# A change to a kernel

A Trainium2 kernel in Tile for eight cores. Each change is traced through the code before it is run; then its result is given, and at the end why.

## The kernel

This version passes the check below.

~~~python
import contextlib
import math
from concourse import bass, mybir
from concourse.libnrt import (PhysicalAddress, get_dma_mask_from_physical, logical_to_physical_core_id)
BF = mybir.dt.bfloat16
F32 = mybir.dt.float32
ALU = mybir.AluOpType
ACTF = mybir.ActivationFunctionType
ENG = mybir.EngineType
def input_shard_spec():
    return {}
def kernel(tc, ins, outs):
    nc = tc.nc
    out = outs[0]
    NB, NH, HD = 8, 16, 32
    SC = 1.0 / math.sqrt(HD)
    xall = ins["x"].rearrange("r (b p) d -> r p b d", p=128)
    call = ins["ctx_1024"].rearrange("r (b p) d -> r p b d", p=128)
    def xv(lo, hi, r):
        return xall[bass.ds(r, 1), :, lo:hi, :].rearrange("r p b d -> p (r b) d")
    def cv(lo, hi, r):
        return call[bass.ds(r, 1), :, lo:hi, :].rearrange("r p b d -> p (r b) d")
    wv = {n: ins["L0_xattn_W" + n].rearrange("(c p) m -> p c m", p=128) for n in "qkvo"}
    keysv = ins["L0_ffn_keys"].rearrange("e (c p) h -> p e c h", p=128)
    valsv = ins["L0_ffn_values"].rearrange("e p d -> p e d")
    pieces = [(b, 0, 512) for b in range(6)] + [(b, u, 256) for b in (6, 7) for u in (0, 256)]
    NP = len(pieces)
    stage = [nc.dram_tensor(f"stage{k}", [7, 128, w], BF) for k, (_, _, w) in enumerate(pieces)]
    stage.append(nc.dram_tensor("stagef", [7, 128, 1], F32))
    FULL = 128.0 * 128.0
    gdr = [nc.dram_tensor(f"gdr{c}", [16, 256], BF) for c in range(4)]
    with contextlib.ExitStack() as es:
        cst = es.enter_context(tc.sbuf_pool(name="cst", bufs=1))
        wk = es.enter_context(tc.sbuf_pool(name="wk", bufs=2))
        ps = es.enter_context(tc.psum_pool(name="ps", bufs=1))
        def k4(shape, name):
            return wk.tile(shape, BF, name=name, tag="k4", bufs=9)
        XT = cst.tile([128, NB, 512], BF, name="XT")
        xt = [XT[:, i, :] for i in range(NB)]
        xb = [cst.tile([128, 512], F32, name=f"xb{i}") for i in range(NB)]
        ctxt = [k4([128, 4, 512], f"ctx{i}") for i in range(2)]
        W = {n: k4([128, 4, 512], f"W{n}") for n in "kqv"}
        W["o"] = cst.tile([128, 4, 512], BF, name="Wo")
        keys = cst.tile([128, 16, 4, 128], BF, name="keys")
        vals = cst.tile([128, 16, 512], BF, name="vals")
        brow = cst.tile([8, 128], BF, name="brow")
        bo_bc = cst.tile([128, 512], BF, name="bo_bc")
        bv_bc = cst.tile([128, 512], BF, name="bv_bc")
        rs_bf = cst.tile([128, 1], BF, name="rs_bf")
        sel = cst.tile([16, 512], BF, name="sel")
        regions = contextlib.ExitStack()
        regions.enter_context(tc.manual_schedule(engines={ENG.PE, ENG.Activation, ENG.DVE, ENG.Pool, ENG.SP}))
        for arm in tc.SwitchCoreId([ENG.SP], n=128):
            r = arm.logical % 8
            nc.sync.dma_start(out=XT[:, 0:2], in_=xall[r, :, 0:2, :])
            nc.sync.dma_start(out=ctxt[0][:, 0:2], in_=call[r, :, 0:2, :])
        nc.scalar.dma_start(out=brow[4:8, :], in_=ins["L0_xattn_bk"].rearrange("(c p) -> c p", p=128))
        nc.scalar.dma_start(out=brow[0:4, :], in_=ins["L0_xattn_bq"].rearrange("(c p) -> c p", p=128))
        nc.sync.dma_start(out=W["k"][:], in_=wv["k"])
        nc.sync.dma_start(out=W["q"][:], in_=wv["q"])
        pid = nc.sync.partition_id()
        ident = cst.tile([128, 128], BF, name="ident")
        nc.gpsimd.memset(ident[:], 1.0)
        nc.gpsimd.affine_select(out=ident[:], in_=ident[:], pattern=[[-1, 128]], compare_op=ALU.is_equal, fill=0.0, base=0, channel_multiplier=1)
        nhalf = cst.tile([128, 1], F32, name="nhalf")
        nc.gpsimd.memset(nhalf[:], -0.5)
        nc.sync.dma_start(out=XT[:, 2:4], in_=xv(2, 4, pid))
        nc.sync.dma_start(out=ctxt[0][:, 2:4], in_=cv(2, 4, pid))
        nc.sync.dma_start(out=W["v"][:], in_=wv["v"])
        nc.sync.dma_start(out=XT[:, 4:8], in_=xv(4, 8, pid))
        nc.gpsimd.dma_start(out=bv_bc[:], in_=ins["L0_xattn_bv"][:].partition_broadcast(128))
        nc.gpsimd.dma_start(out=bo_bc[:], in_=ins["L0_xattn_bo"][:].partition_broadcast(128))
        nc.gpsimd.dma_start(out=sel[:], in_=ins["L0_ffn_expert_sel"][:, :])
        nc.gpsimd.dma_start(out=rs_bf[:], in_=ins["L0_ffn_route_scale"][:].partition_broadcast(128))
        nc.sync.dma_start(out=W["o"][:], in_=wv["o"])
        nc.sync.dma_start(out=ctxt[1][:], in_=cv(4, 8, pid))
        for q in range(2):
            nc.sync.dma_start(out=keys[:, 8 * q:8 * q + 8], in_=keysv[:, 8 * q:8 * q + 8])
        for q in range(2):
            nc.sync.dma_start(out=vals[:, 8 * q:8 * q + 8], in_=valsv[:, 8 * q:8 * q + 8])
        def fp(shape, dt=F32, name="f"):
            return ps.tile(shape, dt, name=name, tag="F", bufs=3)
        ap_ = fp
        Vt = [cst.tile([128, NH, HD + 1], BF, name=f"V{j}") for j in range(NB)]
        for j in range(NB):
            nc.gpsimd.memset(Vt[j][:, :, HD:HD + 1], 1.0)
        QT = [cst.tile([128, 1024], BF, name=f"QT{m}") for m in range(4)]
        KT = [cst.tile([128, 1024], BF, name=f"KT{m}") for m in range(4)]
        slow = []
        clock = [0]
        def chain(*items):
            t = clock[0]
            for d, fn in items:
                t += d
                slow.append((t, fn))
        poolq = []
        def pooled(d, fn):
            poolq.append((clock[0] + d, fn))
        def P(force=False):
            k = 0
            while k < len(poolq):
                if force or poolq[k][0] <= clock[0]:
                    poolq.pop(k)[1]()
                else:
                    k += 1
        def S(n):
            P()
            k = 0
            while n and k < len(slow):
                if slow[k][0] <= clock[0]:
                    slow.pop(k)[1]()
                    n -= 1
                else:
                    k += 1
        def drain(test):
            while not test():
                clock[0] += 1
                S(1)
        xns = {}
        def ln(key, src):
            st = wk.tile([128, 6], F32, name="st", bufs=6)
            mv = wk.tile([128, 2], F32, name="mv", bufs=6)
            rstd = wk.tile([128, 1], F32, name="rstd", bufs=6)
            def apply():
                xn = wk.tile([128, 512], BF, name="xn", bufs=5)
                nc.vector.tensor_scalar(out=xn[:], in0=src, scalar1=mv[:, 0:1], scalar2=rstd[:], op0=ALU.subtract, op1=ALU.mult)
                xns[key] = xn
            def power():
                nc.gpsimd.tensor_tensor(out=rstd[:], in0=rstd[:], in1=nhalf[:], op=ALU.pow)
            def eps():
                nc.vector.tensor_scalar(out=rstd[:], in0=mv[:, 1:2], scalar1=1e-5, scalar2=None, op0=ALU.add)
                power()
            chain((0, lambda: nc.vector.bn_stats(out=st[:], in_=src)),
                  (1, lambda: nc.vector.bn_aggr(out=mv[:], in_=st[:])),
                  (1, eps),
                  (4, apply))
        def ln_pair(i, d=0):
            st = wk.tile([128, 2, 6], F32, name="st2", bufs=3)
            mv = wk.tile([128, 2, 2], F32, name="mv2", bufs=3)
            rstd = wk.tile([128, 2, 1], F32, name="rstd2", bufs=3)
            def stats(u):
                nc.vector.bn_stats(out=st[:, u, :], in_=xt[i + u])
            def aggr(u):
                nc.vector.bn_aggr(out=mv[:, u, :], in_=st[:, u, :])
            def eps():
                nc.vector.tensor_scalar(out=rstd[:], in0=mv[:, :, 1:2], scalar1=1e-5, scalar2=None, op0=ALU.add)
                nc.gpsimd.tensor_tensor(out=rstd[:], in0=rstd[:], in1=nhalf[:].unsqueeze(1).to_broadcast([128, 2, 1]), op=ALU.pow)
            def apply(u):
                xn = wk.tile([128, 512], BF, name="xn", bufs=5)
                nc.vector.tensor_scalar(out=xn[:], in0=xt[i + u], scalar1=mv[:, u, 0:1], scalar2=rstd[:, u, :], op0=ALU.subtract, op1=ALU.mult)
                xns["x", i + u] = xn
            def fin():
                eps()
                for u in range(2):
                    lazy["x", i + u] = lambda u=u: apply(u)
            def early():
                for u in range(2):
                    if ("x", i + u) in lazy:
                        lazy.pop(("x", i + u))()
            ops = [lambda: stats(0), lambda: stats(1), lambda: aggr(0), lambda: aggr(1), fin]
            if d:
                chain(*((d if k == 0 else 0, o) for k, o in enumerate(ops)), (3, early))
            else:
                for o in ops:
                    o()
                chain((1, early))
        lazy = {}
        def xn_get(key):
            if key[0] == "x":
                drain(lambda: key in lazy or key in xns)
            if key in lazy:
                lazy.pop(key)()
            drain(lambda: key in xns)
            return xns.pop(key)
        def transp4(pt, src):
            for c in range(4):
                nc.tensor.transpose(pt[:, c, :], src[:, 128 * c:128 * c + 128], ident[:])
        bT = cst.tile([128, 8], F32, name="bT")
        def unit_tr(dst, src, eng):
            pt = fp([128, 4, 128], BF, "pt")
            transp4(pt, src)
            if eng == "a":
                return lambda: nc.scalar.copy(out=dst, in_=pt[:])
            return lambda: nc.vector.tensor_copy(out=dst, in_=pt[:])
        def unit_kq(T, w, bcol, src, q, m2, eng):
            p = fp([128, 2, 256])
            for u in range(2):
                m = 2 * m2 + u
                for c in range(4):
                    nc.tensor.matmul(p[:, u, :], W[w][:, c, 128 * m:128 * m + 128], src[:, c, :], start=(c == 0), stop=(c == 3))
            def ev():
                for u in range(2):
                    m = 2 * m2 + u
                    dst = T[m][:, 256 * q:256 * q + 256]
                    if eng == "a":
                        nc.scalar.activation(out=dst, in_=p[:, u, :], func=ACTF.Identity, bias=bT[:, bcol + m:bcol + m + 1])
                    else:
                        nc.vector.tensor_scalar(out=dst, in0=p[:, u, :], scalar1=bT[:, bcol + m:bcol + m + 1], scalar2=None, op0=ALU.add)
            return ev
        def unit_v(j):
            cT, b = cTq[j // 2], j % 2
            p = fp([128, 512])
            for c in range(4):
                nc.tensor.matmul(p[:], cT[:, c, 128 * b:128 * b + 128], W["v"][:, c, :], start=(c == 0), stop=(c == 3))
            return lambda: nc.vector.tensor_tensor(out=Vt[j][:, :, 0:HD], in0=p[:].rearrange("p (h d) -> p h d", d=HD), in1=bv_bc[:].rearrange("p (h d) -> p h d", d=HD), op=ALU.add)
        queue = []
        pend = []
        later = []
        def flush():
            while pend:
                pend.pop(0)()
        def F(n=1):
            for _ in range(n):
                clock[0] += 1
                if queue:
                    fn, dl = queue.pop(0)
                    if dl < 99:
                        flush()
                    ev = fn()
                    ls = list(later)
                    later.clear()
                    flush()
                    for f in ls:
                        f()
                    if ev is not None:
                        pend.append(ev)
                else:
                    flush()
                S(2)
        cTq = {}
        xTq = {}
        def tr_c(i, eng):
            if i % 2 == 0:
                cTq[i // 2] = wk.tile([128, 4, 256], BF, name="cT", bufs=3)
            return unit_tr(cTq[i // 2][:, :, 128 * (i % 2):128 * (i % 2) + 128], ctxt[i // 4][:, i % 4, :], eng)
        def tr_x(i, eng):
            if i % 2 == 0:
                xTq[i // 2] = wk.tile([128, 4, 256], BF, name="xT", bufs=2)
            return unit_tr(xTq[i // 2][:, :, 128 * (i % 2):128 * (i % 2) + 128], xn_get(("x", i)), eng)
        def put(fn, dl=99):
            queue.append((fn, dl))
        zero = cst.tile([128, 512], BF, name="zero")
        nc.vector.memset(zero[:], 0.0)
        dps = ps.tile([128, 8, HD + 1], F32, name="dps", tag="O", bufs=1)
        def warm(n):
            for _ in range(n):
                nc.tensor.matmul(dps[:].rearrange("p a b -> p (a b)"), zero[:, 0:128], zero[:, 0:264], start=True, stop=True)
        warm(16)
        ln_pair(0)
        for i in range(2):
            put(lambda i=i: tr_c(i, "a"))
        F(2)
        warm(9)
        pb = ap_([128, 8], BF, "pb")
        nc.tensor.transpose(pb[:], brow[:], ident[0:8, 0:8])
        flush()
        put(lambda: unit_kq(KT, "k", 4, cTq[0], 0, 0, "a"))
        put(lambda: tr_x(0, "v"))
        put(lambda: unit_kq(KT, "k", 4, cTq[0], 0, 1, "a"))
        put(lambda: (warm(4), tr_x(1, "v"), ln_pair(2))[1])
        nc.scalar.copy(out=bT[:], in_=pb[:])
        F(4)
        flush()
        warm(4)
        put(lambda: unit_kq(QT, "q", 0, xTq[0], 0, 0, "a"))
        F(1)
        flush()
        drain(lambda: not slow)
        selT = cst.tile([128, 4, 16], BF, name="selT")
        rs = cst.tile([128, 1], F32, name="rs")
        def unit_sel():
            psel = fp([128, 4, 16], BF, "psel")
            for c in range(4):
                nc.tensor.transpose(psel[:, c, :], sel[:, 128 * c:128 * c + 128], ident[0:16, 0:16])
            def ev():
                nc.vector.tensor_copy(out=selT[:], in_=psel[:])
                nc.vector.tensor_copy(out=rs[:], in_=rs_bf[:])
            return ev
        def add_xb(i):
            nc.gpsimd.tensor_tensor(out=xb[i][:], in0=xt[i], in1=bo_bc[:], op=ALU.add)
        def TX(i, e="v"):
            put(lambda: tr_x(i, e), 0)
        def TC(i, e="v"):
            put(lambda: tr_c(i, e), 0)
        def Q(q, m):
            put(lambda: unit_kq(QT, "q", 0, xTq[q], q, m, "v"), 0)
        def K(q, m):
            put(lambda: unit_kq(KT, "k", 4, cTq[q], q, m, "a"), 0)
        def V(j):
            put(lambda: unit_v(j), 0)
        put(lambda: unit_kq(QT, "q", 0, xTq[0], 0, 1, "a"), 0)
        TX(2, "a"), TX(3, "a"), V(0), Q(1, 0), V(1), Q(1, 1)
        TC(2), TC(3), K(1, 0), K(1, 1), V(2), TX(4)
        TX(5), Q(2, 0), Q(2, 1), TC(4), TC(5), put(unit_sel, 0), V(3)
        K(2, 0), K(2, 1), TX(6), TX(7), V(4)
        Q(3, 0), Q(3, 1), TC(6), TC(7), V(5)
        K(3, 0), K(3, 1), V(6), V(7)
        PT = {}
        def scores(j, g):
            if not 0 <= j < NB:
                return
            lo = 128 if j == 0 else 0
            hi = 256 if j == NB - 1 else 384
            q0 = 128 * (j - 1)
            s = ps.tile([128, 4, 512], F32, name="s", tag="S", bufs=1)
            for i in range(4):
                nc.tensor.matmul(s[:, i, lo:hi], KT[g][32 * i:32 * i + 32, 128 * j:128 * j + 128],
                                 QT[g][32 * i:32 * i + 32, q0 + lo:q0 + hi], start=True, stop=True,
                                 tile_position=(32 * i, 0))
            pt = wk.tile([128, 4, 384], BF, name="PT", bufs=15)
            nc.scalar.activation(out=pt[:, :, lo:hi], in_=s[:, :, lo:hi], func=ACTF.Exp, scale=SC)
            def masks():
                if j > 0:
                    nc.gpsimd.affine_select(out=pt[:, :, 0:128], in_=pt[:, :, 0:128], pattern=[[0, 4], [1, 128]], compare_op=ALU.is_ge, fill=0.0, base=0, channel_multiplier=-1)
                if j < NB - 1:
                    nc.gpsimd.affine_select(out=pt[:, :, 256:384], in_=pt[:, :, 256:384], pattern=[[0, 4], [-1, 128]], compare_op=ALU.is_ge, fill=0.0, base=0, channel_multiplier=1)
            pooled(2, masks)
            PT[j, g] = pt
        st = {}
        rcall = cst.tile([128, NB, NH], F32, name="rcall")
        def ok(b):
            return 0 <= b < NB
        def pv(b, h2):
            js = [j for j in (b - 1, b, b + 1) if ok(j)]
            o = ps.tile([128, 8, HD + 1], F32, name="o", tag="O", bufs=1)
            for k in range(8):
                h = 8 * h2 + k
                for j in js:
                    sl = 128 * (b - j + 1)
                    nc.tensor.matmul(o[:, k, :], PT[j, h // 4][:, h % 4, sl:sl + 128], Vt[j][:, h, :], start=(j == js[0]), stop=(j == js[-1]))
            st["o"] = o
        def norm(b, h2):
            o = st["o"]
            if h2 == 0:
                st["ao"] = wk.tile([128, 512], BF, name="ao", bufs=2)
            rc = rcall[:, b, 8 * h2:8 * h2 + 8].unsqueeze(2)
            nc.vector.reciprocal(out=rc, in_=o[:, :, HD:HD + 1])
            nc.vector.tensor_tensor(out=st["ao"][:, 256 * h2:256 * h2 + 256].rearrange("p (h d) -> p h d", d=HD), in0=o[:, :, 0:HD], in1=rc.to_broadcast([128, 8, HD]), op=ALU.mult)
        x2T = {}
        gT = {}
        gbc = {}
        lsd = {}
        def router(a, lg):
            c, u = divmod(a, 2)
            if u == 0:
                lsd[c] = wk.tile([128, 2, 16], F32, name="ls", bufs=2)
            ls = lsd[c]
            nc.vector.tensor_copy(out=ls[:, u, :], in_=lg[:])
            if u == 0:
                return
            ex = wk.tile([128, 2, 16], F32, name="ex", bufs=2)
            m8 = wk.tile([128, 2, 8], F32, name="m8", bufs=2)
            sg = wk.tile([128, 2, 16], F32, name="sg", bufs=2)
            gs = wk.tile([128, 2, 16], F32, name="gs", bufs=2)
            sm = wk.tile([128, 2, 1], F32, name="sm", bufs=2)
            gb = wk.tile([128, 2, 16], BF, name="gb", bufs=2)
            hold = {}
            def vmax(v):
                nc.vector.max(out=m8[:, v, :], in_=ls[:, v, :])
            def pick(v):
                nc.vector.scalar_tensor_tensor(out=gs[:, v, :], in0=ls[:, v, :], scalar=m8[:, v, 3:4], in1=sg[:, v, :], op0=ALU.is_ge, op1=ALU.mult, accum_out=sm[:, v, :])
            def gate(v):
                nc.vector.tensor_scalar(out=gb[:, v, :], in0=gs[:, v, :], scalar1=sm[:, v, :], scalar2=rs[:], op0=ALU.mult, op1=ALU.mult)
            def tr():
                pg = hold["pg"] = ap_([16, 2, 128], BF, "pg")
                for v in range(2):
                    nc.tensor.transpose(pg[:, v, :], gb[:, v, :], ident[:])
            def fin():
                nc.vector.tensor_copy(out=gT[c][:], in_=hold["pg"][:].rearrange("p a b -> p (a b)"))
                nc.sync.dma_start(out=gdr[c][:], in_=gT[c][:])
                gbc[c] = []
                for q in range(2):
                    t = k4([128, 8, 256], "gbc")
                    nc.sync.dma_start(out=t[:], in_=gdr[c][8 * q:8 * q + 8, :].partition_broadcast(128))
                    gbc[c].append(t)
                queue_ffn(c)
            nc.scalar.activation(out=ex[:], in_=ls[:], func=ACTF.Exp, scale=-1.0)
            chain((0, lambda: vmax(0)), (0, lambda: vmax(1)),
                  (0, lambda: nc.vector.tensor_scalar(out=ex[:], in0=ex[:], scalar1=1.0, scalar2=None, op0=ALU.add)),
                  (1, lambda: nc.vector.reciprocal(out=sg[:], in_=ex[:])),
                  (0, lambda: pick(0)), (0, lambda: pick(1)),
                  (1, lambda: nc.vector.tensor_scalar(out=sm[:], in0=sm[:], scalar1=1e-9, scalar2=None, op0=ALU.max)),
                  (0, lambda: nc.vector.reciprocal(out=sm[:], in_=sm[:])),
                  (0, lambda: gate(0)), (0, lambda: gate(1)),
                  (1, tr), (1, fin))
        cc = regions.enter_context(tc.collective(replica_groups=[list(range(8))], shared_outs=[s[:] for s in stage], sems=NP + 1))
        XL = cst.tile([128, 4, 256], BF, name="XL")
        flag = cst.tile([128, 1], F32, name="flag")
        frow = cst.tile([1, 8], F32, name="frow")
        nc.vector.memset(frow[:], FULL)
        ones = cst.tile([128, 128], BF, name="ones")
        nc.vector.memset(ones[:], 1.0)
        def src(c):
            return flag[:] if c == NP else xt[c] if c < 6 else XL[:, c - 6, :]
        def unit_flag():
            lo = wk.tile([128, NB, NH], F32, name="lo", bufs=1)
            cnt = wk.tile([128, 1], F32, name="cnt", bufs=1)
            cb = wk.tile([128, 1], BF, name="cb", bufs=1)
            nc.vector.tensor_scalar(out=lo[:], in0=rcall[:], scalar1=1e-30, scalar2=None, op0=ALU.is_ge)
            nc.vector.scalar_tensor_tensor(out=lo[:], in0=rcall[:], scalar=1e30, in1=lo[:], op0=ALU.is_le, op1=ALU.mult, accum_out=cnt[:])
            nc.vector.tensor_copy(out=cb[:], in_=cnt[:])
            def tr():
                pf = fp([128, 1], F32, "pf")
                nc.tensor.matmul(pf[:], ones[:], cb[:], start=True, stop=True)
                def ev():
                    nc.vector.tensor_copy(out=flag[:], in_=pf[:])
                    later.append(lambda: send(NP))
                    stores.append(NP)
                return ev
            queue.insert(min(3, len(queue)), (tr, 99))
        def send(c):
            for arm in tc.SwitchCoreId([ENG.Pool], n=128):
                lg = arm.logical
                r = lg % 8
                dst = logical_to_physical_core_id(lg - r, arm.node_id_4, trn_type="TRN2")
                me = arm.pa.phys
                if r != 0:
                    mask = get_dma_mask_from_physical(me, dst)
                    pa = PhysicalAddress.from_phys(dst)
                    cc.remote_dma(stage[c][r - 1], src(c), remote_sem=cc.sems[c], pid=pa.pnc, routing_id=pa.rid, dma_engine_mask=mask)
                else:
                    cc.wait_entry_barrier(synchronizes=[stage[c][:]])
                    n = sum(bin(get_dma_mask_from_physical(logical_to_physical_core_id(lg + q, arm.node_id_4, trn_type="TRN2"), me)).count("1") for q in range(1, 8))
                    cc.wait_inc(cc.sems[c], n, acquire=[stage[c][:]])
        def store(cs):
            with tc.If(pid == 0):
                for c in cs:
                    if c == NP:
                        nc.sync.dma_start(out=frow[0:1, 0:1], in_=flag[0:1, :])
                        nc.sync.dma_start(out=frow[0:1, 1:8], in_=stage[NP][:, 0:1, :].rearrange("q o z -> (o z) q"), allow_slow_non_contiguous=True)
                        continue
                    i, c0, w = pieces[c]
                    nc.sync.dma_start(out=out[0, 128 * i:128 * i + 128, c0:c0 + w], in_=src(c))
                    nc.sync.dma_start(out=out[1:8, 128 * i:128 * i + 128, c0:c0 + w], in_=stage[c][:])
        stores = []
        sent = {}
        def flush_stores(s):
            ready = [c for c in stores if sent.setdefault(c, s) < s]
            if ready:
                store(ready)
                for c in ready:
                    stores.remove(c)
        def queue_ffn(c):
            hT = [None, None]
            def f1(k):
                if k % 4 == 0:
                    hT[k // 4] = k4([128, 8, 256], "hT")
                p = fp([128, 2, 256])
                for u in range(2):
                    for cc_ in range(4):
                        nc.tensor.matmul(p[:, u, :], keys[:, 2 * k + u, cc_, :], x2T[c][:, cc_, :], start=(cc_ == 0), stop=(cc_ == 3))
                kk = 2 * (k % 4)
                h = hT[k // 4]
                g = gbc[c][k // 4]
                return lambda: nc.vector.scalar_tensor_tensor(out=h[:, kk:kk + 2, :], in0=p[:], scalar=0.0, in1=g[:, kk:kk + 2, :], op0=ALU.max, op1=ALU.mult)
            hold = {}
            def f2(b, k):
                i = 2 * c + b
                if k == 0:
                    hold[b] = fp([128, 512])
                p = hold[b]
                for e in range(4 * k, 4 * k + 4):
                    nc.tensor.matmul(p[:], hT[e // 8][:, e % 8, 128 * b:128 * b + 128], vals[:, e, :], start=(e == 0), stop=(e == 15))
                if k < 3:
                    return None
                def ev():
                    nc.vector.tensor_tensor(out=xt[i], in0=p[:], in1=xb[i][:], op=ALU.add)
                    later.append(lambda: send(i))
                    stores.append(i)
                return ev
            def f2h(b, u, k):
                cs = slice(256 * u, 256 * u + 256)
                n = 6 + 2 * b + u
                if k == 0:
                    hold["h", b, u] = fp([128, 256])
                p = hold["h", b, u]
                for e in range(8 * k, 8 * k + 8):
                    nc.tensor.matmul(p[:], hT[e // 8][:, e % 8, 128 * b:128 * b + 128], vals[:, e, cs], start=(e == 0), stop=(e == 15))
                if k < 1:
                    return None
                def ev():
                    nc.vector.tensor_tensor(out=XL[:, n - 6, :], in0=p[:], in1=xb[6 + b][:, cs], op=ALU.add)
                    later.append(lambda: send(n))
                    stores.append(n)
                return ev
            for k in range(8):
                put(lambda k=k: f1(k))
            for b in range(2):
                if c == 3:
                    for u in range(2):
                        for k in range(2):
                            put(lambda b=b, u=u, k=k: f2h(b, u, k))
                    continue
                for k in range(4):
                    put(lambda b=b, k=k: f2(b, k))
        def slot(s, T):
            b = s - 2
            a = s - 3
            flush()
            P(True)
            done = [0]
            def FF():
                n = T[done[0]]
                done[0] += 1
                if n:
                    F(n)
                elif s < 2:
                    clock[0] += 1
                    flush()
                    S(2)
                    d = fp([128, 512], F32, "d")
                    for _ in range(2):
                        nc.tensor.matmul(d[:], zero[:, 0:128], zero[:], start=True, stop=True)
                else:
                    clock[0] += 1
                    flush()
                    S(2)
            scores(s, 0)
            if ok(b):
                pv(b, 0)
            FF()
            if ok(b):
                norm(b, 0)
            if s < 1:
                ln_pair(4, 2)
                ln_pair(6, 18)
            scores(s, 1)
            if ok(b):
                pv(b, 1)
            FF()
            if ok(b):
                norm(b, 1)
            if ok(a):
                c = a // 2
                if a % 2 == 0:
                    x2T[c] = wk.tile([128, 4, 256], BF, name="x2T", bufs=2)
                    gT[c] = wk.tile([16, 256], BF, name="gT", bufs=2)
            scores(s, 2)
            FF()
            if ok(b):
                pt = ap_([128, 4, 128], BF, "pt")
                transp4(pt, st["ao"])
            FF()
            if ok(b):
                aoT = wk.tile([128, 4, 128], BF, name="aoT", bufs=2)
                nc.vector.tensor_copy(out=aoT[:], in_=pt[:])
            FF()
            if ok(b):
                p = ap_([128, 512])
                for cc_ in range(4):
                    nc.tensor.matmul(p[:], aoT[:, cc_, :], W["o"][:, cc_, :], start=(cc_ == 0), stop=(cc_ == 3))
            FF()
            scores(s, 3)
            if ok(b):
                nc.vector.tensor_tensor(out=xb[b][:], in0=p[:], in1=xb[b][:], op=ALU.add)
                ln(("y", b), xb[b][:])
            if ok(a):
                xn = xn_get(("y", a))
                pt = ap_([128, 4, 128], BF, "pt")
                transp4(pt, xn)
            FF()
            if ok(a):
                nc.vector.tensor_copy(out=x2T[c][:, :, 128 * (a % 2):128 * (a % 2) + 128], in_=pt[:])
                lg = ap_([128, 16], F32, "lg")
                for cc_ in range(4):
                    nc.tensor.matmul(lg[:], x2T[c][:, cc_, 128 * (a % 2):128 * (a % 2) + 128], selT[:, cc_, :], start=(cc_ == 0), stop=(cc_ == 3))
            FF()
            if ok(a):
                router(a, lg)
        pooled(9, lambda: add_xb(0))
        E = (1, 1, 0, 1, 1, 0, 1, 0)
        G = (2, 1, 1, 0, 1, 1, 1, 1)
        for s, T in enumerate([(2, 2, 2, 0, 0, 0, 1, 0), (2, 1, 1, 0, 0, 0, 1, 1), (2, 1, 0, 1, 1, 1, 1, 0), E, E,
                               (1, 1, 0, 0, 1, 0, 0, 0), (1, 1, 1, 0, 1, 1, 1, 1), (1, 1, 1, 0, 1, 1, 1, 1), G, G, G]):
            slot(s, T)
            if s == 9:
                unit_flag()
            if s == 10:
                for _ in range(3):
                    F(1)
            if s < 7:
                pooled(4, lambda s=s: add_xb(s + 1))
            flush_stores(s)
        drain(lambda: not slow)
        P(True)
        k = 0
        while queue:
            F(1)
            k += 1
            flush_stores(100 + k // 2)
        flush()
        for f in later:
            f()
        for c in list(stores):
            store([c])
        def tr_to(dst, src):
            pt = fp([128, 4, 128], BF, "pt")
            transp4(pt, src)
            nc.vector.tensor_copy(out=dst, in_=pt[:])
        def norm_rows(src):
            s6 = wk.tile([128, 6], F32, name="st", bufs=6)
            mv = wk.tile([128, 2], F32, name="mv", bufs=6)
            rstd = wk.tile([128, 1], F32, name="rstd", bufs=6)
            xn = wk.tile([128, 512], BF, name="xn", bufs=5)
            nc.vector.bn_stats(out=s6[:], in_=src)
            nc.vector.bn_aggr(out=mv[:], in_=s6[:])
            nc.vector.tensor_scalar(out=rstd[:], in0=mv[:, 1:2], scalar1=1e-5, scalar2=None, op0=ALU.add)
            nc.gpsimd.tensor_tensor(out=rstd[:], in0=rstd[:], in1=nhalf[:], op=ALU.pow)
            nc.vector.tensor_scalar(out=xn[:], in0=src, scalar1=mv[:, 0:1], scalar2=rstd[:], op0=ALU.subtract, op1=ALU.mult)
            return xn
        def exact_batch(r):
            nc.sync.dma_start(out=XT[:], in_=xv(0, NB, r))
            ct = [k4([128, 4, 512], "ct") for _ in range(2)]
            for u in range(2):
                nc.sync.dma_start(out=ct[u][:], in_=cv(4 * u, 4 * u + 4, r))
            for i in range(NB):
                blk = slice(128 * i, 128 * i + 128)
                for kind in range(2):
                    T = wk.tile([128, 4, 128], BF, name="aoT", bufs=2)
                    tr_to(T[:], norm_rows(xt[i]) if kind else ct[i // 4][:, i % 4, :])
                    p = fp([128, 4, 128])
                    for m in range(4):
                        for c in range(4):
                            nc.tensor.matmul(p[:, m, :], W["q" if kind else "k"][:, c, 128 * m:128 * m + 128], T[:, c, :], start=(c == 0), stop=(c == 3))
                    for m in range(4):
                        bc = m + (0 if kind else 4)
                        nc.vector.tensor_scalar(out=(QT if kind else KT)[m][:, blk], in0=p[:, m, :], scalar1=bT[:, bc:bc + 1], scalar2=None, op0=ALU.add)
                    if not kind:
                        p = fp([128, 512])
                        for c in range(4):
                            nc.tensor.matmul(p[:], T[:, c, :], W["v"][:, c, :], start=(c == 0), stop=(c == 3))
                        nc.vector.tensor_tensor(out=Vt[i][:, :, 0:HD], in0=p[:].rearrange("p (h d) -> p h d", d=HD), in1=bv_bc[:].rearrange("p (h d) -> p h d", d=HD), op=ALU.add)
                add_xb(i)
            for i in range(NB):
                exact_block(r, i)
        def exact_block(r, i):
            js = [j for j in (i - 1, i, i + 1) if ok(j)]
            nk = 128 * len(js)
            k0 = 128 * js[0]
            ao = wk.tile([128, 512], BF, name="ao", bufs=2)
            for h in range(NH):
                g, u = divmod(h, 4)
                rows = slice(32 * u, 32 * u + 32)
                p = fp([128, 384])
                nc.tensor.matmul(p[:, 0:nk], QT[g][rows, 128 * i:128 * i + 128], KT[g][rows, k0:k0 + nk], start=True, stop=True, tile_position=(32 * u, 0))
                sc = wk.tile([128, 384], F32, name="sc", tag="k4", bufs=9)
                nc.vector.tensor_scalar(out=sc[:, 0:nk], in0=p[:, 0:nk], scalar1=SC, scalar2=None, op0=ALU.mult)
                if i > 0:
                    nc.gpsimd.affine_select(out=sc[:, 0:128], in_=sc[:, 0:128], pattern=[[1, 128]], compare_op=ALU.is_ge, fill=-1e9, base=0, channel_multiplier=-1)
                if i < NB - 1:
                    nc.gpsimd.affine_select(out=sc[:, nk - 128:nk], in_=sc[:, nk - 128:nk], pattern=[[-1, 128]], compare_op=ALU.is_ge, fill=-1e9, base=0, channel_multiplier=1)
                mx = wk.tile([128, 1], F32, name="mx", bufs=2)
                nc.vector.tensor_reduce(out=mx[:], in_=sc[:, 0:nk], axis=mybir.AxisListType.X, op=ALU.max)
                nc.vector.tensor_scalar(out=mx[:], in0=mx[:], scalar1=-1.0, scalar2=None, op0=ALU.mult)
                pb_ = wk.tile([128, 4, 128], BF, name="eP", tag="k4", bufs=9)
                sm_ = wk.tile([128, 1], F32, name="es", bufs=2)
                nc.scalar.activation(out=pb_[:].rearrange("p a b -> p (a b)")[:, 0:nk], in_=sc[:, 0:nk], func=ACTF.Exp, bias=mx[:], accum_out=sm_[:])
                pt = fp([128, 4, 128], BF, "pt")
                for k in range(len(js)):
                    nc.tensor.transpose(pt[:, k, :], pb_[:, k, :], ident[:])
                pT = wk.tile([128, 4, 128], BF, name="ePT", tag="k4", bufs=9)
                nc.vector.tensor_copy(out=pT[:, 0:len(js), :], in_=pt[:, 0:len(js), :])
                o = fp([128, HD])
                for k, j in enumerate(js):
                    nc.tensor.matmul(o[:], pT[:, k, :], Vt[j][:, h, 0:HD], start=(k == 0), stop=(k == len(js) - 1))
                rc = wk.tile([128, 1], F32, name="er", bufs=2)
                nc.vector.reciprocal(out=rc[:], in_=sm_[:])
                nc.vector.tensor_scalar(out=ao[:, 32 * h:32 * h + 32], in0=o[:], scalar1=rc[:], scalar2=None, op0=ALU.mult)
            aoT = wk.tile([128, 4, 128], BF, name="aoT", bufs=2)
            tr_to(aoT[:], ao)
            p = fp([128, 512])
            for c in range(4):
                nc.tensor.matmul(p[:], aoT[:, c, :], W["o"][:, c, :], start=(c == 0), stop=(c == 3))
            nc.vector.tensor_tensor(out=xb[i][:], in0=p[:], in1=xb[i][:], op=ALU.add)
            yT = wk.tile([128, 4, 128], BF, name="aoT", bufs=2)
            tr_to(yT[:], norm_rows(xb[i][:]))
            lg = fp([128, 16], F32, "lg")
            for c in range(4):
                nc.tensor.matmul(lg[:], yT[:, c, :], selT[:, c, :], start=(c == 0), stop=(c == 3))
            ls = wk.tile([128, 16], F32, name="els", bufs=1)
            ex = wk.tile([128, 16], F32, name="eex", bufs=1)
            m8 = wk.tile([128, 8], F32, name="em8", bufs=1)
            gs = wk.tile([128, 16], F32, name="egs", bufs=1)
            sm = wk.tile([128, 1], F32, name="esm", bufs=1)
            nc.vector.tensor_copy(out=ls[:], in_=lg[:])
            nc.vector.max(out=m8[:], in_=ls[:])
            nc.scalar.activation(out=ex[:], in_=ls[:], func=ACTF.Exp, scale=-1.0)
            nc.vector.tensor_scalar(out=ex[:], in0=ex[:], scalar1=1.0, scalar2=None, op0=ALU.add)
            nc.vector.reciprocal(out=ex[:], in_=ex[:])
            nc.vector.scalar_tensor_tensor(out=gs[:], in0=ls[:], scalar=m8[:, 3:4], in1=ex[:], op0=ALU.is_ge, op1=ALU.mult, accum_out=sm[:])
            nc.vector.tensor_scalar(out=sm[:], in0=sm[:], scalar1=1e-9, scalar2=None, op0=ALU.max)
            nc.vector.reciprocal(out=sm[:], in_=sm[:])
            nc.vector.tensor_scalar(out=gs[:], in0=gs[:], scalar1=sm[:], scalar2=rs[:], op0=ALU.mult, op1=ALU.mult)
            acc = ps.tile([128, 4, 512], F32, name="acc", tag="S", bufs=1)
            for g in range(4):
                p = fp([128, 4, 128])
                for u in range(4):
                    for c in range(4):
                        nc.tensor.matmul(p[:, u, :], yT[:, c, :], keys[:, 4 * g + u, c, :], start=(c == 0), stop=(c == 3))
                hg = wk.tile([128, 4, 128], BF, name="hg", tag="k4", bufs=9)
                for u in range(4):
                    nc.vector.tensor_scalar(out=hg[:, u, :], in0=p[:, u, :], scalar1=0.0, scalar2=gs[:, 4 * g + u:4 * g + u + 1], op0=ALU.max, op1=ALU.mult)
                hT = wk.tile([128, 4, 128], BF, name="hTe", tag="k4", bufs=9)
                tr_to(hT[:], hg[:].rearrange("p a b -> p (a b)"))
                for u in range(4):
                    e = 4 * g + u
                    nc.tensor.matmul(acc[:, 0, :], hT[:, u, :], vals[:, e, :], start=(e == 0), stop=(e == 15))
            oe = wk.tile([128, 512], BF, name="ao", bufs=2)
            nc.vector.tensor_tensor(out=oe[:], in0=acc[:, 0, :], in1=xb[i][:], op=ALU.add)
            nc.sync.dma_start(out=out[bass.ds(r, 1), 128 * i:128 * i + 128, :].rearrange("r p d -> p (r d)"), in_=oe[:])
        low = cst.tile([1, 1], F32, name="low")
        badi = cst.tile([1, 1], mybir.dt.int32, name="badi")
        nc.vector.tensor_reduce(out=low[:], in_=frow[:], axis=mybir.AxisListType.X, op=ALU.min)
        nc.vector.tensor_scalar(out=badi[:], in0=low[:], scalar1=FULL - 0.5, scalar2=None, op0=ALU.is_lt)
        regions.close()
        bad = nc.values_load(badi[0:1, 0:1], min_val=0, max_val=1)
        with tc.If(bad > 0):
            for n in "kqv":
                W[n] = k4([128, 4, 512], "W" + n)
                nc.sync.dma_start(out=W[n][:], in_=wv[n])
            with tc.For_i(0, NB) as r:
                exact_batch(r)
~~~

## The check

Each version is built for the chip and then run in the instruction-level simulator with its race detector on. The run must end, and the outputs must be finite and agree with the reference within bounds. A version can fail by a data race, a semaphore race, a deadlock, NaN or inf, wrong values, a read of memory that it has not written, or a refusal by the build. The simulator fills memory that was never written with NaN and refuses most reads of bytes that still belong to an earlier tile. Tile gives a tile its slot at its first write; tiles of one tag take their slots in the order in which the code first writes them, while other ready work may be reordered; a deadlock over slots is found when the kernel is built. The race detector takes semaphore waits and drains, with what follows from them, as order. Queue order serves between TensorE's matmuls and transposes, except in the row-tile case below; on another engine it does not order a compute instruction's write after an earlier compute instruction's read, whatever the distance. It also counts as data races, when nothing orders them, two engines on one PSUM bank and 32-partition quadrant, reads included; two matmuls from different row tiles of one tiling mode into one bank and quadrant; and two Pool instructions in which different Q7 cores both read or both write the same 16 partitions, the cores being counted from each operand's start partition. A wait on an engine's compute instruction covers its earlier compute instructions. Most reads of SBUF or PSUM bytes last written under another tensor's name are refused, padding included.

## Change 1, to the kernel above

~~~diff
--- before.py
+++ after.py
@@ -23,7 +23,7 @@
     wv = {n: ins["L0_xattn_W" + n].rearrange("(c p) m -> p c m", p=128) for n in "qkvo"}
     keysv = ins["L0_ffn_keys"].rearrange("e (c p) h -> p e c h", p=128)
     valsv = ins["L0_ffn_values"].rearrange("e p d -> p e d")
-    pieces = [(b, 0, 512) for b in range(6)] + [(b, u, 256) for b in (6, 7) for u in (0, 256)]
+    pieces = [(b, 0, 512) for b in range(6)] + [(6, 0, 256), (6, 256, 256), (7, 0, 256), (7, 256, 128), (7, 384, 128)]
     NP = len(pieces)
     stage = [nc.dram_tensor(f"stage{k}", [7, 128, w], BF) for k, (_, _, w) in enumerate(pieces)]
     stage.append(nc.dram_tensor("stagef", [7, 128, 1], F32))
@@ -56,8 +56,9 @@
             nc.sync.dma_start(out=ctxt[0][:, 0:2], in_=call[r, :, 0:2, :])
         nc.scalar.dma_start(out=brow[4:8, :], in_=ins["L0_xattn_bk"].rearrange("(c p) -> c p", p=128))
         nc.scalar.dma_start(out=brow[0:4, :], in_=ins["L0_xattn_bq"].rearrange("(c p) -> c p", p=128))
-        nc.sync.dma_start(out=W["k"][:], in_=wv["k"])
-        nc.sync.dma_start(out=W["q"][:], in_=wv["q"])
+        for u in range(2):
+            for n in "kq":
+                nc.sync.dma_start(out=W[n][:, :, 256 * u:256 * u + 256], in_=wv[n][:, :, 256 * u:256 * u + 256])
         pid = nc.sync.partition_id()
         ident = cst.tile([128, 128], BF, name="ident")
         nc.gpsimd.memset(ident[:], 1.0)
@@ -67,11 +68,11 @@
         nc.sync.dma_start(out=XT[:, 2:4], in_=xv(2, 4, pid))
         nc.sync.dma_start(out=ctxt[0][:, 2:4], in_=cv(2, 4, pid))
         nc.sync.dma_start(out=W["v"][:], in_=wv["v"])
+        nc.sync.dma_start(out=bv_bc[:], in_=ins["L0_xattn_bv"][:].partition_broadcast(128))
         nc.sync.dma_start(out=XT[:, 4:8], in_=xv(4, 8, pid))
-        nc.gpsimd.dma_start(out=bv_bc[:], in_=ins["L0_xattn_bv"][:].partition_broadcast(128))
-        nc.gpsimd.dma_start(out=bo_bc[:], in_=ins["L0_xattn_bo"][:].partition_broadcast(128))
-        nc.gpsimd.dma_start(out=sel[:], in_=ins["L0_ffn_expert_sel"][:, :])
-        nc.gpsimd.dma_start(out=rs_bf[:], in_=ins["L0_ffn_route_scale"][:].partition_broadcast(128))
+        nc.sync.dma_start(out=bo_bc[:], in_=ins["L0_xattn_bo"][:].partition_broadcast(128))
+        nc.sync.dma_start(out=sel[:], in_=ins["L0_ffn_expert_sel"][:, :])
+        nc.sync.dma_start(out=rs_bf[:], in_=ins["L0_ffn_route_scale"][:].partition_broadcast(128))
         nc.sync.dma_start(out=W["o"][:], in_=wv["o"])
         nc.sync.dma_start(out=ctxt[1][:], in_=cv(4, 8, pid))
         for q in range(2):
@@ -87,6 +88,8 @@
         QT = [cst.tile([128, 1024], BF, name=f"QT{m}") for m in range(4)]
         KT = [cst.tile([128, 1024], BF, name=f"KT{m}") for m in range(4)]
         slow = []
+        banked = set()
+        tight = [False]
         clock = [0]
         def chain(*items):
             t = clock[0]
@@ -107,7 +110,7 @@
             P()
             k = 0
             while n and k < len(slow):
-                if slow[k][0] <= clock[0]:
+                if slow[k][0] <= clock[0] and not (tight[0] and slow[k][1] in banked):
                     slow.pop(k)[1]()
                     n -= 1
                 else:
@@ -132,8 +135,8 @@
                 power()
             chain((0, lambda: nc.vector.bn_stats(out=st[:], in_=src)),
                   (1, lambda: nc.vector.bn_aggr(out=mv[:], in_=st[:])),
-                  (1, eps),
-                  (4, apply))
+                  (0, eps),
+                  (2, apply))
         def ln_pair(i, d=0):
             st = wk.tile([128, 2, 6], F32, name="st2", bufs=3)
             mv = wk.tile([128, 2, 2], F32, name="mv2", bufs=3)
@@ -226,7 +229,7 @@
                         pend.append(ev)
                 else:
                     flush()
-                S(2)
+                S(3)
         cTq = {}
         xTq = {}
         def tr_c(i, eng):
@@ -245,27 +248,41 @@
         def warm(n):
             for _ in range(n):
                 nc.tensor.matmul(dps[:].rearrange("p a b -> p (a b)"), zero[:, 0:128], zero[:, 0:264], start=True, stop=True)
-        warm(16)
-        ln_pair(0)
+        warm(14)
+        lnf = []
+        for i in range(2):
+            st0 = wk.tile([128, 6], F32, name="st", bufs=6)
+            mv0 = wk.tile([128, 2], F32, name="mv", bufs=6)
+            rstd0 = wk.tile([128, 1], F32, name="rstd", bufs=6)
+            nc.vector.bn_stats(out=st0[:], in_=xt[i])
+            nc.vector.bn_aggr(out=mv0[:], in_=st0[:])
+            nc.vector.tensor_scalar(out=rstd0[:], in0=mv0[:, 1:2], scalar1=1e-5, scalar2=None, op0=ALU.add)
+            nc.gpsimd.tensor_tensor(out=rstd0[:], in0=rstd0[:], in1=nhalf[:], op=ALU.pow)
+            lnf.append((mv0, rstd0))
         for i in range(2):
             put(lambda i=i: tr_c(i, "a"))
         F(2)
-        warm(9)
+        for i in range(2):
+            xn = wk.tile([128, 512], BF, name="xn", bufs=5)
+            nc.vector.tensor_scalar(out=xn[:], in0=xt[i], scalar1=lnf[i][0][:, 0:1], scalar2=lnf[i][1][:], op0=ALU.subtract, op1=ALU.mult)
+            xns["x", i] = xn
+            if i == 0:
+                e0 = tr_x(0, "v")
+                e0()
         pb = ap_([128, 8], BF, "pb")
         nc.tensor.transpose(pb[:], brow[:], ident[0:8, 0:8])
         flush()
+        nc.scalar.copy(out=bT[:], in_=pb[:])
         put(lambda: unit_kq(KT, "k", 4, cTq[0], 0, 0, "a"))
-        put(lambda: tr_x(0, "v"))
-        put(lambda: unit_kq(KT, "k", 4, cTq[0], 0, 1, "a"))
-        put(lambda: (warm(4), tr_x(1, "v"), ln_pair(2))[1])
-        nc.scalar.copy(out=bT[:], in_=pb[:])
-        F(4)
+        F(1)
+        put(lambda: tr_x(1, "v"))
+        F(1)
         flush()
-        warm(4)
+        warm(3)
         put(lambda: unit_kq(QT, "q", 0, xTq[0], 0, 0, "a"))
         F(1)
         flush()
-        drain(lambda: not slow)
+        ln_pair(2)
         selT = cst.tile([128, 4, 16], BF, name="selT")
         rs = cst.tile([128, 1], F32, name="rs")
         def unit_sel():
@@ -288,13 +305,12 @@
             put(lambda: unit_kq(KT, "k", 4, cTq[q], q, m, "a"), 0)
         def V(j):
             put(lambda: unit_v(j), 0)
-        put(lambda: unit_kq(QT, "q", 0, xTq[0], 0, 1, "a"), 0)
-        TX(2, "a"), TX(3, "a"), V(0), Q(1, 0), V(1), Q(1, 1)
-        TC(2), TC(3), K(1, 0), K(1, 1), V(2), TX(4)
-        TX(5), Q(2, 0), Q(2, 1), TC(4), TC(5), put(unit_sel, 0), V(3)
-        K(2, 0), K(2, 1), TX(6), TX(7), V(4)
-        Q(3, 0), Q(3, 1), TC(6), TC(7), V(5)
-        K(3, 0), K(3, 1), V(6), V(7)
+        K(0, 1), put(lambda: unit_kq(QT, "q", 0, xTq[0], 0, 1, "v"), 0), TC(2), TX(2), TX(3), Q(1, 0)
+        Q(1, 1), TC(3), V(0), K(1, 0), V(1), K(1, 1)
+        TX(4), TX(5), V(2), Q(2, 0), Q(2, 1), TC(4)
+        put(unit_sel, 0), TC(5), V(3), K(2, 0), K(2, 1)
+        TX(6), TX(7), V(4), Q(3, 0), Q(3, 1)
+        TC(6), TC(7), V(5), K(3, 0), K(3, 1), V(6), V(7)
         PT = {}
         def scores(j, g):
             if not 0 <= j < NB:
@@ -341,6 +357,7 @@
         gbc = {}
         lsd = {}
         def router(a, lg):
+            print('SLOT router',a,clock[0],[t for t,_ in slow])
             c, u = divmod(a, 2)
             if u == 0:
                 lsd[c] = wk.tile([128, 2, 16], F32, name="ls", bufs=2)
@@ -373,6 +390,7 @@
                     t = k4([128, 8, 256], "gbc")
                     nc.sync.dma_start(out=t[:], in_=gdr[c][8 * q:8 * q + 8, :].partition_broadcast(128))
                     gbc[c].append(t)
+                print('PUSH',c,len(queue))
                 queue_ffn(c)
             nc.scalar.activation(out=ex[:], in_=ls[:], func=ACTF.Exp, scale=-1.0)
             chain((0, lambda: vmax(0)), (0, lambda: vmax(1)),
@@ -383,15 +401,19 @@
                   (0, lambda: nc.vector.reciprocal(out=sm[:], in_=sm[:])),
                   (0, lambda: gate(0)), (0, lambda: gate(1)),
                   (1, tr), (1, fin))
+            banked.update((tr, fin))
         cc = regions.enter_context(tc.collective(replica_groups=[list(range(8))], shared_outs=[s[:] for s in stage], sems=NP + 1))
-        XL = cst.tile([128, 4, 256], BF, name="XL")
+        XL = cst.tile([128, 2, 512], BF, name="XL")
         flag = cst.tile([128, 1], F32, name="flag")
         frow = cst.tile([1, 8], F32, name="frow")
         nc.vector.memset(frow[:], FULL)
         ones = cst.tile([128, 128], BF, name="ones")
         nc.vector.memset(ones[:], 1.0)
         def src(c):
-            return flag[:] if c == NP else xt[c] if c < 6 else XL[:, c - 6, :]
+            if c == NP:
+                return flag[:]
+            i, c0, w = pieces[c]
+            return xt[c] if c < 6 else XL[:, i - 6, c0:c0 + w]
         def unit_flag():
             lo = wk.tile([128, NB, NH], F32, name="lo", bufs=1)
             cnt = wk.tile([128, 1], F32, name="cnt", bufs=1)
@@ -468,18 +490,18 @@
                     later.append(lambda: send(i))
                     stores.append(i)
                 return ev
-            def f2h(b, u, k):
-                cs = slice(256 * u, 256 * u + 256)
-                n = 6 + 2 * b + u
+            def f2h(n, k, nk):
+                i, c0, w = pieces[n]
+                b = i - 6
                 if k == 0:
-                    hold["h", b, u] = fp([128, 256])
-                p = hold["h", b, u]
-                for e in range(8 * k, 8 * k + 8):
-                    nc.tensor.matmul(p[:], hT[e // 8][:, e % 8, 128 * b:128 * b + 128], vals[:, e, cs], start=(e == 0), stop=(e == 15))
-                if k < 1:
+                    hold["h", n] = fp([128, 256])
+                p = hold["h", n]
+                for e in range(16 // nk * k, 16 // nk * (k + 1)):
+                    nc.tensor.matmul(p[:, 0:w], hT[e // 8][:, e % 8, 128 * b:128 * b + 128], vals[:, e, c0:c0 + w], start=(e == 0), stop=(e == 15))
+                if k < nk - 1:
                     return None
                 def ev():
-                    nc.vector.tensor_tensor(out=XL[:, n - 6, :], in0=p[:], in1=xb[6 + b][:, cs], op=ALU.add)
+                    nc.vector.tensor_tensor(out=XL[:, b, c0:c0 + w], in0=p[:, 0:w], in1=xb[i][:, c0:c0 + w], op=ALU.add)
                     later.append(lambda: send(n))
                     stores.append(n)
                 return ev
@@ -487,9 +509,11 @@
                 put(lambda k=k: f1(k))
             for b in range(2):
                 if c == 3:
-                    for u in range(2):
-                        for k in range(2):
-                            put(lambda b=b, u=u, k=k: f2h(b, u, k))
+                    for n in range(6, NP):
+                        nk = pieces[n][2] // 128
+                        if pieces[n][0] == 6 + b:
+                            for k in range(nk):
+                                put(lambda n=n, k=k, nk=nk: f2h(n, k, nk))
                     continue
                 for k in range(4):
                     put(lambda b=b, k=k: f2(b, k))
@@ -507,14 +531,14 @@
                 elif s < 2:
                     clock[0] += 1
                     flush()
-                    S(2)
+                    S(3)
                     d = fp([128, 512], F32, "d")
                     for _ in range(2):
                         nc.tensor.matmul(d[:], zero[:, 0:128], zero[:], start=True, stop=True)
                 else:
                     clock[0] += 1
                     flush()
-                    S(2)
+                    S(3)
             scores(s, 0)
             if ok(b):
                 pv(b, 0)
@@ -530,54 +554,54 @@
             FF()
             if ok(b):
                 norm(b, 1)
+            scores(s, 2)
             if ok(a):
                 c = a // 2
                 if a % 2 == 0:
-                    x2T[c] = wk.tile([128, 4, 256], BF, name="x2T", bufs=2)
+                    x2T[c] = wk.tile([128, 4, 256], BF, name="x2T", bufs=3)
                     gT[c] = wk.tile([16, 256], BF, name="gT", bufs=2)
-            scores(s, 2)
-            FF()
+                xn = xn_get(("y", a))
+                py = ap_([128, 4, 128], BF, "pt")
+                transp4(py, xn)
             if ok(b):
                 pt = ap_([128, 4, 128], BF, "pt")
                 transp4(pt, st["ao"])
+            if ok(a):
+                nc.vector.tensor_copy(out=x2T[c][:, :, 128 * (a % 2):128 * (a % 2) + 128], in_=py[:])
+            tight[0] = ok(b)
             FF()
+            tight[0] = False
             if ok(b):
                 aoT = wk.tile([128, 4, 128], BF, name="aoT", bufs=2)
                 nc.vector.tensor_copy(out=aoT[:], in_=pt[:])
             FF()
+            scores(s, 3)
             if ok(b):
                 p = ap_([128, 512])
                 for cc_ in range(4):
                     nc.tensor.matmul(p[:], aoT[:, cc_, :], W["o"][:, cc_, :], start=(cc_ == 0), stop=(cc_ == 3))
+            if ok(a):
+                lg = ps.tile([128, 16], F32, name="lg", tag="O", bufs=1)
+                for cc_ in range(4):
+                    nc.tensor.matmul(lg[:], x2T[c][:, cc_, 128 * (a % 2):128 * (a % 2) + 128], selT[:, cc_, :], start=(cc_ == 0), stop=(cc_ == 3))
+            tight[0] = ok(b)
             FF()
-            scores(s, 3)
+            tight[0] = False
             if ok(b):
                 nc.vector.tensor_tensor(out=xb[b][:], in0=p[:], in1=xb[b][:], op=ALU.add)
                 ln(("y", b), xb[b][:])
             if ok(a):
-                xn = xn_get(("y", a))
-                pt = ap_([128, 4, 128], BF, "pt")
-                transp4(pt, xn)
+                router(a, lg)
             FF()
-            if ok(a):
-                nc.vector.tensor_copy(out=x2T[c][:, :, 128 * (a % 2):128 * (a % 2) + 128], in_=pt[:])
-                lg = ap_([128, 16], F32, "lg")
-                for cc_ in range(4):
-                    nc.tensor.matmul(lg[:], x2T[c][:, cc_, 128 * (a % 2):128 * (a % 2) + 128], selT[:, cc_, :], start=(cc_ == 0), stop=(cc_ == 3))
-            FF()
-            if ok(a):
-                router(a, lg)
         pooled(9, lambda: add_xb(0))
-        E = (1, 1, 0, 1, 1, 0, 1, 0)
-        G = (2, 1, 1, 0, 1, 1, 1, 1)
-        for s, T in enumerate([(2, 2, 2, 0, 0, 0, 1, 0), (2, 1, 1, 0, 0, 0, 1, 1), (2, 1, 0, 1, 1, 1, 1, 0), E, E,
-                               (1, 1, 0, 0, 1, 0, 0, 0), (1, 1, 1, 0, 1, 1, 1, 1), (1, 1, 1, 0, 1, 1, 1, 1), G, G, G]):
+        G = (2, 1, 1, 1, 2, 1)
+        A = (1, 1, 1, 1, 1, 1)
+        E = (1, 1, 1, 0, 1, 1)
+        for s, T in enumerate([(2, 1, 1, 1, 1, 0), A, A, E, E, E, A, G, G, G, G, G]):
+            print('SLOT',s,len(queue),clock[0],len(slow))
             slot(s, T)
             if s == 9:
                 unit_flag()
-            if s == 10:
-                for _ in range(3):
-                    F(1)
             if s < 7:
                 pooled(4, lambda s=s: add_xb(s + 1))
             flush_stores(s)
~~~

### Trace

1. Diff in order.
 - `pieces`: 11 entries instead of 10, so NP=11, 12 `stage` tensors and `sems=12`.
 - `W["k"]` and `W["q"]` load in two column halves each; `bv_bc`, `bo_bc`, `sel` and `rs_bf` move from the Pool queue to SP.
 - `banked`/`tight` make `S` skip `tr`/`fin`; `ln` delays shrink; `S(3)` replaces `S(2)`.
 - Preamble: direct LN for blocks 0 and 1 (tags st, mv, rstd, xn), an early `tr_x(0)`, `bT` copied earlier, `ln_pair(2)` later, a drain removed.
 - Unit queue reordered.
 - `print` calls; `XL` becomes [128,2,512]; `src` and `f2h` are indexed through `pieces`.
 - `slot`: `py` and `pt` sit together, `lg` moves to tag O, x2T gets bufs=3, there are six FF calls, and 12 slots of six entries.

2. Pieces. `XL[:, i - 6, c0:c0 + w]` is 2 x 512 columns; piece 9 is (7,256,128) and piece 10 is (7,384,128). In `f2h`, w=256 gives nk=2 with e 0..7 and 8..15; w=128 gives nk=1 with e 0..15. So start at e==0 and stop at e==15 occur once per group. The reads `p[:, 0:w]` match the columns written. `for n in range(6, NP)` with `pieces[n][0] == 6 + b` covers 6,7 and then 8,9,10. `src(11)` is the flag, and `stage[NP]` is still the appended F32 tensor. Output columns of block 7 are 0..255, 256..383 and 384..511. Complete.

3. DMAs. Can SP take the four moved loads? The DMA page of the Trainium skill allows casts only from GpSimd. `bq`, `bk` and the weights already load into BF tiles through Activation and SP, so those inputs are bf16; `rs_bf` being BF and then copied to F32 `rs` suggests the same for route scale, though its dtype is not printed. SP already issues `partition_broadcast` for `gbc`. The W halves write columns 0..255 and 256..511, every column read. A small doubt remains over the 1-element broadcast.

4. Preamble. The F tag has 3 slots. `F(2)` issues tr_c 0 and 1; since dl is 99, the second unit flushes the first evacuation, leaving one pending. `e0 = tr_x(0, "v")` takes the third slot and is evacuated at once. `pb` takes a freed slot; `flush()` then empties the pending copy. `nc.scalar.copy(out=bT[:], in_=pb[:])` precedes the first `unit_kq` evacuation, which reads `bT`. `xns["x", i]` is set for both blocks before each `xn_get`; its drain test passes at once, so no endless loop. `tr_x(1)` is flushed before the Q unit reads `xTq[0]`.

5. Is each K, Q, V region emitted before its reader? Slot 0, T=(2,1,1,1,1,0): FF0 issues K(0,1) and Q(0,1); FF1 issues TC(2), whose dl=0 flushes Q(0,1). `scores(0,2)` follows, so KT[2], QT[2] columns 0..255 exist. The rest of slot 0 is TX2, TX3, Q(1,0); the flush in slot 0's last `FF` emits Q(1,0) before `scores(1,0)` reads QT columns up to 383. Slot 1 runs Q(1,1), TC3, V0, K(1,0), V1, K(1,1); Q(1,1) is flushed at FF1, before `scores(1,2)`.

6. Middle and last trips. Slot 2 reads KT from 256: K(1,*) is flushed; `pv(0)` needs V0, V1, present. It issues TX4, TX5, V2, Q(2,0), Q(2,1), TC4. Slot 3 (five units): unit_sel, TC5, V3, K(2,0), K(2,1); selT is flushed at FF1, before `lg`. Slot 4: TX6, TX7, V4, Q(3,0), Q(3,1), before `scores(5)` reads QT to 895. Slot 5: TC6, TC7, V5, K(3,0), K(3,1), before `scores(6)` reads KT 768..895. Slot 6: V6, V7 before `pv(5)`, `pv(6)`. Every region has its writer first.

7. F slots. Live at the worst in slot s: a pending unit u, `pg`, `py`, `pt`. Could `pt` wait for ever? `py` is released by the x2T copy on VectorE, which depends only on the already issued `py` transposes, so `pt` gets its slot. A following dl=99 unit may wait for u; u's evacuation follows in the same `F` and depends only on work emitted before it. `tight` stops `pg` being opened while `pt` or the W["o"] output is held. An f2 accumulator held across units adds one slot, but its later steps allocate nothing. The flag's `pf`, inserted after slot 9, runs in slot 10, where b=8 is not ok: no `pt`, no W["o"] tile, and `tight` is false. No cycle.

8. `S` with skips: `tr` and `fin` are both in `banked`, so neither overtakes the other; earlier chain members have earlier list places and no later time. With (0, eps), aggr is still popped first. Closed.

9. `lg` in tag O. The matmul comes after `norm(b, 1)` read `o`; the copy `ls[:, u, :]` in `router` is emitted in the same slot, before the next `pv`. One bank, one slot, readers ordered by the slot release. The PSUM page of the Trainium skill makes access by two engines to one bank and quadrant at the same time an error; the release keeps ScalarE out of this bank and VectorE and TensorE apart.

10. Rings. PT: 12 live tiles plus `scores(s,0)` and `scores(s,1)` is 14 of 15; `pv(b,0)` frees two and `pv(b,1)` two more before `scores(s,2)`. x2T[3] is first written in slot 9, long after x2T[0]'s f1 reads in slots 6 and 7. k4: at most gbc and hT of two neighbouring groups plus one further gbc pair, under 9 once the weights are released after V7.

11. Can a store be emitted before its `send`? `later` runs only with a non-empty queue. The backlog is about 18 units entering slot 6, then 12, 20, 21 entering 7, 9, 10, so it never empties. Piece 0's evacuation is flushed opening slot 8, its send follows at the first F, and its store comes in slot 9. At the tail the remaining sends run before `store([c])`.

12. Space: x2T adds 2,048 bytes per partition. Listed sums: k4 36,864, PT 46,080, QT/KT 16,384, keys and vals 32,768, xb 16,384, XT 8,192, Vt 8,448, and the rest; about 206,700 against about 212,800. It fits, by roughly 6 KiB.

13. The `print` calls touch nothing on the chip. Weighing: no fault is established. The riskiest new access is `scores(0,2)` on KT/QT, closed by the dl=0 flush at TC(2) in FF1; next is `lg` in the shared O bank, closed by the `ls` copy before the next `pv`. The forecast is a pass, with residual doubt about slots and the SP loads.

Verdict before the run: it passes the check (chance of passing: 77 in 100).

### Result

The version passed the check.

## Why change 1 passed

A near version deadlocked:

~~~text
concourse.bass_interp.DeadlockException: Deadlock detected!
Tile pg_1792 (needed by I-1793, InstMatmult from kernel.py::382) is waiting for a slot of tag 'F' of pool 'ps' (bufs=3); all of that tag's slots are held by f_1755, f_1771, lg_1776.
If the tiles on a line above must be live at the same time, raise bufs= for their tag or give some of them another tag.
Core 0, ins I-1794, InstMatmult from kernel.py::382 deadlocked waiting for instruction I-1793, InstMatmult from kernel.py::382 to start in instruction I-1794
Core 0, ins I-1795, InstTensorCopy from kernel.py::384 deadlocked waiting for instruction I-1793, InstMatmult from kernel.py::382 to complete in instruction I-1795
[cut]
~~~

From that version to this one (the hunks that bear on the fault; 5 others are left out):

~~~diff
--- before.py
+++ after.py
@@ -89,4 +89,6 @@
         KT = [cst.tile([128, 1024], BF, name=f"KT{m}") for m in range(4)]
         slow = []
+        banked = set()
+        tight = [False]
         clock = [0]
         def chain(*items):
@@ -109,5 +111,5 @@
             k = 0
             while n and k < len(slow):
-                if slow[k][0] <= clock[0]:
+                if slow[k][0] <= clock[0] and not (tight[0] and slow[k][1] in banked):
                     slow.pop(k)[1]()
                     n -= 1
@@ -400,4 +402,5 @@
                   (0, lambda: gate(0)), (0, lambda: gate(1)),
                   (1, tr), (1, fin))
+            banked.update((tr, fin))
         cc = regions.enter_context(tc.collective(replica_groups=[list(range(8))], shared_outs=[s[:] for s in stage], sems=NP + 1))
         XL = cst.tile([128, 2, 512], BF, name="XL")
@@ -566,5 +569,7 @@
             if ok(a):
                 nc.vector.tensor_copy(out=x2T[c][:, :, 128 * (a % 2):128 * (a % 2) + 128], in_=py[:])
+            tight[0] = ok(b)
             FF()
+            tight[0] = False
             if ok(b):
                 aoT = wk.tile([128, 4, 128], BF, name="aoT", bufs=2)
@@ -577,8 +582,10 @@
                     nc.tensor.matmul(p[:], aoT[:, cc_, :], W["o"][:, cc_, :], start=(cc_ == 0), stop=(cc_ == 3))
             if ok(a):
-                lg = ap_([128, 16], F32, "lg")
+                lg = ps.tile([128, 16], F32, name="lg", tag="O", bufs=1)
                 for cc_ in range(4):
                     nc.tensor.matmul(lg[:], x2T[c][:, cc_, 128 * (a % 2):128 * (a % 2) + 128], selT[:, cc_, :], start=(cc_ == 0), stop=(cc_ == 3))
+            tight[0] = ok(b)
             FF()
+            tight[0] = False
             if ok(b):
                 nc.vector.tensor_tensor(out=xb[b][:], in0=p[:], in1=xb[b][:], op=ALU.add)
~~~

The weakest place is the `FF()` after the `W["o"]` matmuls. There `p` is held until the later `xb[b]` add, and `lg` until the copy in `router(a, lg)`; both are emitted after that `FF()`.

The near version kept `lg` in tag F, and its `S` could emit `tr` and `fin` inside that `FF()`. The message shows `pg_1792` waiting while `f_1755`, `f_1771` and `lg_1776` hold all three slots. By the numbering `f_1771` is likely `p`, and `f_1755` likely an f2 accumulator; the message does not say. I-1795, an InstTensorCopy waiting on I-1793, is likely `fin`'s copy of `pg`. It precedes the freeing add and copy in VectorE's emitted order, so the cycle closes.

In the passing version `tight[0] = ok(b)` plus `slow[k][1] in banked` hold `tr` and `fin` back in that `FF()`, and `lg` sits in tag O after `norm(b, 1)` has read `o`. The same flag guards the `FF()` in which `pt` is live.

The deciding rule comes from the message: when all of its tag's slots are held, a tile waits until a holder is released. Code order decides that the release comes too late. Which of the two edits alone would suffice: not run.

On a chip. No chip run of this version is shown, and a pass in the simulator leaves that open.

The trace in hindsight. Step 7, with step 9, decided it: `tight` keeps `pg` from opening while `pt` or the `W["o"]` tile is held, and `lg` uses tag O.

Step 10 is false in "is 14 of 15": `pv(b,0)` stands before `scores(s,1)`, so the peak is 13, at `scores(s,0)`. Its k4 count is false too: `gbc` and `hT` of two groups plus a further `gbc` pair make ten tiles, not under 9. The queue runs a group's `f2` units before the next group's `f1` units, so in code order at most two `gbc` pairs and one `hT` pair, six tiles, are live once the weights are released.

Step 9 is false in "the release keeps ScalarE out of this bank": no ScalarE instruction touches a tile of tag O, and the Exp in `router` reads the SBUF copy `ls`. The release orders only TensorE and VectorE there.

Step 11 is false in "12, 20, 21 entering 7, 9, 10": entering 7, 8, 9 and 10 the queue holds 12, 20, 12 and 21. It still never empties.

The pass settles the doubts over the SP loads and the F slots for the build and the simulator. Step 3's dtype of route scale rested on an unprinted line; step 12's "the rest" was not itemised.

To carry over. When a deferred work list can open a tile of a small shared tag in the middle of a slot, list the tiles held there whose releasing reads are emitted later, and, where they can hold all of the tag's slots, check that the new tile cannot be emitted, with its own reader, ahead of those reads.
